# A change to a kernel

A Trainium2 kernel in raw Bass. Each change is traced through the code before it is run; then its result is given, and at the end why.

## The inputs

From the reference program:

~~~python
kernel_name = 'mk_adj_resnorm_d2_adj_r2_614c04'
~~~

The reference program's inputs, by name, type and shape:

~~~text
x: float32 [8, 1024, 128]
adj: float32 [1024, 1024]
L0_gnn_Theta1: float32 [640, 128]
L0_gnn_bias: float32 [128]
L1_gnn_W: float32 [128, 128]
L1_gnn_a_src: float32 [128, 1]
L1_gnn_a_dst: float32 [128, 1]
~~~

## The kernel

This version passes the check below.

~~~python
from contextlib import ExitStack
import concourse.bass as bass
from concourse import mybir
F32, F32R, BF16, U8 = mybir.dt.float32, mybir.dt.float32r, mybir.dt.bfloat16, mybir.dt.uint8
ALU = mybir.AluOpType
ACT = mybir.ActivationFunctionType
P = 128
B, N, F = 8, 1024, 128
K = N // P
PAIR = 2
GROUPS = B // PAIR
SLOTS = 2 * K
STEPS = PAIR * K
RING = 8
HB, MB = 2, 3
BANK = 512
HW = F + 3
PVW = F + 1
PV_PER_BANK = BANK // PVW
PV_BANKS = -(-K // PV_PER_BANK)
ALPHA, EPS, MASKED = 0.2, 1e-5, -1e30
XT_TILE, D_TILE, JUNK_TILE = 3, 5, 7
MAXES = {slot: (slot // 4, (2 * (slot % 4), 2 * (slot % 4) + 1)) for slot in range(K)}
STEPS_IN = {slot: (2 * (slot - K), 2 * (slot - K) + 1) for slot in range(K, SLOTS)}
PV_IN = {9: (0, 1), 10: (2, 3), 11: (4, 5), 12: (6, 7), 14: (8, 9, 10), 15: (11, 12, 13), SLOTS: (14, 15)}
EPI_SLOT = 13
class Signal:
    def __init__(self, sem, per, first, unit=1):
        self.sem, self.per, self.first, self.unit = sem, per, first, unit
    def level(self, t, i):
        return (t - self.first) * (self.per * self.unit) + (i + 1) * self.unit
def wait(eng, signal, t, i, up=None):
    level = signal.level(t, i)
    if up is not None:
        if not isinstance(level, int):
            register = eng.alloc_register()
            eng.reg_mov(register, level)
            level = register
        eng.wait_ge(up, 1)
    eng.wait_ge(signal.sem, level)
    if up is not None and not isinstance(level, int):
        eng.free_register(level)
def chebyshev_then_attention(nc, x, xt, adj, adjt, theta, bias, w, wt, a_src, a_dst, ident_in, out):
    with ExitStack() as ctx:
        def sb(name, shape, dt=F32):
            return ctx.enter_context(nc.sbuf_tensor(name, shape, dt))
        def sem(name):
            return ctx.enter_context(nc.semaphore(name))
        a_hi = sb("a_hi", [P, K, N], F32R)
        a_lo = sb("a_lo", [P, K, N], F32R)
        neg = sb("neg", [P, K, N], BF16)
        mask_t = sb("mask_t", [P, K, N], U8)
        y_hi = sb("y_hi", [P, K, PAIR * F], F32R)
        y_lo = sb("y_lo", [P, K, PAIR * F], F32R)
        z_hi = sb("z_hi", [P, K, PAIR * F], F32R)
        z_lo = sb("z_lo", [P, K, PAIR * F], F32R)
        xt_sb = sb("xt_sb", [P, K, PAIR, P])
        xn = sb("xn", [P, PAIR, K, F])
        xres = sb("xres", [P, PAIR, K, F])
        haug = sb("haug", [P, PAIR, K, HW])
        rows_ab = sb("rows_ab", [P, PAIR, 2, N])
        ring = sb("ring", [P, RING, N])
        ident = sb("ident", [P, P])
        t24 = sb("t24", [P, F])
        t13 = sb("t13", [P, F])
        t0 = sb("t0", [P, F])
        w_aug = sb("w_aug", [P, F + 2])
        ones = sb("ones", [P, P], F32R)
        bias_r = sb("bias_r", [P, PAIR * F], F32R)
        minus_half = sb("minus_half", [P, 2 * K])
        stats1 = sb("stats1", [P, PAIR, 6])
        mv1 = sb("mv1", [P, K, PAIR, 2])
        rstd1 = sb("rstd1", [P, K, PAIR])
        nmr1 = sb("nmr1", [P, K, PAIR])
        stats2 = sb("stats2", [P, PAIR, K, 6])
        mv2 = sb("mv2", [P, PAIR, K, 2])
        rstd2 = sb("rstd2", [P, PAIR, K])
        nmr2 = sb("nmr2", [P, PAIR, K])
        d_col = sb("d_col", [P, PAIR, K])
        d02 = sb("d02", [P, PAIR, K])
        dmax = sb("dmax", [P, K])
        logit = sb("logit", [P, K])
        m_col = sb("m_col", [P, K])
        ab_col = sb("ab_col", [P, PAIR, 2, K])
        rsum = sb("rsum", [P, PAIR, K])
        hop_ps = ctx.enter_context(nc.psum_tensor("hop_ps", [P, HB, BANK], F32))
        misc_ps = ctx.enter_context(nc.psum_tensor("misc_ps", [P, MB, BANK], F32))
        pv_ps = ctx.enter_context(nc.psum_tensor("pv_ps", [P, PV_BANKS, BANK], F32))
        d_row = nc.dram_tensor("d_row", [PAIR, P, K], F32, kind="Internal").ap()
        ab_row = nc.dram_tensor("ab_row", [PAIR, P, 2, K], F32, kind="Internal").ap()
        consts_in, theta_in = sem("consts_in"), sem("theta_in")
        a_in = [sem(f"a_in{k}") for k in range(K)]
        at_in = [sem(f"at_in{k}") for k in range(K)]
        a_hi_done, a_lo_done, neg_done, mask_done = sem("a_hi_done"), sem("a_lo_done"), sem("neg_done"), sem("mask_done")
        theta_done, wa_mm, w_done, half_done, bias_done, dve_setup = (
            sem("theta_done"), sem("wa_mm"), sem("w_done"), sem("half_done"), sem("bias_done"), sem("dve_setup"))
        xt_in = [Signal(sem(f"xt_in{c}"), 1, 0, 16) for c in range(K)]
        x_in = Signal(sem("x_in"), 1, 0, 16)
        y_mm, y_hi_done, y_lo_done = (Signal(sem(s), K, 0) for s in ("y_mm", "y_hi_done", "y_lo_done"))
        hop_mm = Signal(sem("hop_mm"), SLOTS, 0)
        z_hi_done, z_lo_done = (Signal(sem(s), K, 0) for s in ("z_hi_done", "z_lo_done"))
        x1_done, bn1_done, mv1_done, eps1_done, rstd1_done, nmr1_done, xn_done = (
            Signal(sem(s), K, 0) for s in ("x1_done", "bn1_done", "mv1_done", "eps1_done", "rstd1_done", "nmr1_done", "xn_done"))
        tr_mm, xt_ev, h_mm, h_ev = (Signal(sem(s), K, 1) for s in ("tr_mm", "xt_ev", "h_mm", "h_ev"))
        xres_in = Signal(sem("xres_in"), PAIR, 1, 16)
        d_ready, ab_ready = (Signal(sem(s), PAIR, 1) for s in ("d_ready", "ab_ready"))
        d_out, ab_out = (Signal(sem(s), PAIR, 1, 16) for s in ("d_out", "ab_out"))
        d_in = [Signal(sem(f"d_in{b}"), 1, 1, 16) for b in range(PAIR)]
        ab_in = [Signal(sem(f"ab_in{b}"), 1, 1, 16) for b in range(PAIR)]
        max_done, logit_done, m_done = Signal(sem("max_done"), STEPS, 1), Signal(sem("logit_done"), PAIR, 1), Signal(sem("m_done"), PAIR, 1)
        t2_done, z_done, exp_done, p_done, pv_mm = (
            Signal(sem(s), STEPS, 1) for s in ("t2_done", "z_done", "exp_done", "p_done", "pv_mm"))
        rsum_done, elu_done, w_sum, y_done, bn2_done, mv2_done, eps2_done, rstd2_done, nmr2_done, out_done = (
            Signal(sem(s), PAIR, 1) for s in
            ("rsum_done", "elu_done", "w_sum", "y_done", "bn2_done", "mv2_done", "eps2_done", "rstd2_done", "nmr2_done", "out_done"))
        out_stored = Signal(sem("out_stored"), PAIR, 1, 16)
        def passes(eng, one_pass):
            one_pass(0, True, False)
            with eng.Fori(1, GROUPS) as t:
                one_pass(t, True, True)
            one_pass(GROUPS, False, True)
        def misc_free(eng, t, pos, layer0_only):
            prev = pos - MB
            if prev < 0:
                wait(eng, y_lo_done, t - 1, prev + K)
            elif prev < K:
                wait(eng, xt_ev, t, prev)
            elif prev < 2 * K:
                if not layer0_only:
                    wait(eng, h_ev, t, prev - K)
            else:
                wait(eng, y_lo_done, t, prev - 2 * K)
        block = ctx.enter_context(nc.Block())
        @block.sync
        def _(sp):
            for dst, src in ((ident[:], ident_in), (w_aug[:, 0:F], w)):
                sp.dma_start(dst, src).then_inc(consts_in, 16)
            sp.dma_start(xres[:, 1, 0, :], wt).then_inc(consts_in, 16)
            sp.dma_start(xres[:, 1, 1, 0:1], a_src).then_inc(consts_in, 16)
            sp.dma_start(xres[:, 1, 1, 1:2], a_dst).then_inc(consts_in, 16)
            sp.dma_start(xres[0:1, 1, 2, :], bias).then_inc(consts_in, 16)
            sp.dma_start(xres[1:2, 1, 2, :], bias).then_inc(consts_in, 16)
            for k in range(1, K, 2):
                sp.dma_start(ring[:, k, :], adj[:, k, :]).then_inc(a_in[k], 16)
            sp.dma_start(xn[:], x[0]).then_inc(x_in.sem, 16)
            for k in range(K):
                sp.wait_ge(a_hi_done, k + 1)
                sp.wait_ge(a_lo_done, k + 1)
                sp.wait_ge(neg_done, k + 1)
                sp.dma_start(ring[:, k, :], adjt[:, k, :]).then_inc(at_in[k], 16)
            def one_pass(t, layer0, layer1):
                if not layer1:
                    return
                for b in range(PAIR):
                    wait(sp, d_ready, t, b)
                    sp.dma_start(d_row[b], d_col[:, b, :]).then_inc(d_out.sem, 16)
                    wait(sp, d_out, t, b)
                    sp.dma_start(ring[:, D_TILE + b, :],
                                 d_row[b].rearrange("(o p) k -> o (p k)", o=1).broadcast_to([P, N])).then_inc(d_in[b].sem, 16)
                def rows_to_all(b):
                    wait(sp, ab_ready, t, b)
                    sp.dma_start(ab_row[b], ab_col[:, b]).then_inc(ab_out.sem, 16)
                    wait(sp, ab_out, t, b)
                    sp.dma_start(rows_ab[:, b].rearrange("p a n -> p (a n)"),
                                 ab_row[b].rearrange("(o p) a k -> o (p a k)", o=1).broadcast_to([P, 2 * N])
                                 ).then_inc(ab_in[b].sem, 16)
                rows_to_all(0)
                wait(sp, xn_done, t - 1, K - 1)
                for b in range(PAIR):
                    sp.dma_start(xres[:, b], xn[:, b]).then_inc(xres_in.sem, 16)
                if layer0:
                    wait(sp, xres_in, t, PAIR - 1, theta_done)
                    wait(sp, tr_mm, t, K - 1)
                    sp.dma_start(xn[:], x[t]).then_inc(x_in.sem, 16)
                rows_to_all(1)
                wait(sp, out_stored, t, PAIR - 1, theta_done)
            passes(sp, one_pass)
        @block.gpsimd
        def _(pool):
            nc.gpsimd.memset(minus_half[:], -0.5).then_inc(half_done, 1)
            pool.wait_ge(half_done, 1)
            def rstd1_of(t, c):
                wait(pool, mv1_done, t, c, half_done)
                nc.gpsimd.tensor_scalar(rstd1[:, c, :], mv1[:, c, :, 1], EPS, 1.0, ALU.add, ALU.mult)
                nc.gpsimd.tensor_scalar(nmr1[:, c, :], mv1[:, c, :, 0], -1.0, 0.0, ALU.mult, ALU.add).then_inc(eps1_done.sem, 1)
                wait(pool, eps1_done, t, c)
                nc.gpsimd.tensor_tensor(rstd1[:, c, :], rstd1[:, c, :], minus_half[:, 0:PAIR], ALU.pow).then_inc(rstd1_done.sem, 1)
                wait(pool, rstd1_done, t, c)
                nc.gpsimd.tensor_tensor(nmr1[:, c, :], nmr1[:, c, :], rstd1[:, c, :], ALU.mult).then_inc(nmr1_done.sem, 1)
            def norm2_of(t, b):
                wait(pool, mv2_done, t, b, half_done)
                nc.gpsimd.tensor_scalar(rstd2[:, b], mv2[:, b, :, 1], EPS, 1.0, ALU.add, ALU.mult)
                nc.gpsimd.tensor_scalar(nmr2[:, b], mv2[:, b, :, 0], -1.0, 0.0, ALU.mult, ALU.add).then_inc(eps2_done.sem, 1)
                wait(pool, eps2_done, t, b)
                nc.gpsimd.tensor_tensor(rstd2[:, b], rstd2[:, b], minus_half[:, 0:K], ALU.pow).then_inc(rstd2_done.sem, 1)
                wait(pool, rstd2_done, t, b)
                nc.gpsimd.tensor_tensor(nmr2[:, b], nmr2[:, b], rstd2[:, b], ALU.mult).then_inc(nmr2_done.sem, 1)
                wait(pool, nmr2_done, t, b, half_done)
                for k in range(K):
                    last = nc.gpsimd.tensor_scalar(xres[:, b, k, :], xres[:, b, k, :], rstd2[:, b, k:k + 1], nmr2[:, b, k:k + 1],
                                                   ALU.mult, ALU.add)
                last.then_inc(out_done.sem, 1)
            def store(t, b):
                wait(pool, out_done, t, b, half_done)
                pool.dma_start(out[t - 1][:, b], xres[:, b]).then_inc(out_stored.sem, 16)
            def one_pass(t, layer0, layer1):
                for slot in range(SLOTS):
                    if layer0 and slot >= K:
                        rstd1_of(t, slot - K)
                    if layer1 and slot == EPI_SLOT + 1:
                        norm2_of(t, 0)
                    if layer1 and slot == EPI_SLOT + 2:
                        store(t, 0)
                if layer1:
                    norm2_of(t, 1)
                    store(t, 1)
            passes(pool, one_pass)
        @block.scalar
        def _(act):
            act.dma_start(xres[:, 0, 0:5, :], theta).then_inc(theta_in, 16)
            for c in range(K):
                act.dma_start(xt_sb[:, c], xt[0][:, c]).then_inc(xt_in[c].sem, 16)
            for k in range(0, K, 2):
                act.dma_start(ring[:, k, :], adj[:, k, :]).then_inc(a_in[k], 16)
            act.wait_ge(wa_mm, 1)
            nc.scalar.copy(w_aug[:, F:F + 2], misc_ps[:, 0, 0:2]).then_inc(w_done, 1)
            for k in range(K):
                act.wait_ge(a_in[k], 16)
                nc.scalar.copy(a_hi[:, k, :], ring[:, k, :]).then_inc(a_hi_done, 1)
            def copy_y_hi(t, c):
                wait(act, y_mm, t, c)
                if not (isinstance(t, int) and t == 0):
                    wait(act, hop_mm, t - 1, K - 1)
                nc.scalar.copy(y_hi[:, c, :], misc_ps[:, (2 * K + c) % MB, 0:PAIR * F]).then_inc(y_hi_done.sem, 1)
            def copy_z_hi(t, c):
                wait(act, hop_mm, t, c)
                if not (isinstance(t, int) and t == 0):
                    wait(act, hop_mm, t - 1, SLOTS - 1)
                nc.scalar.copy(z_hi[:, c, :], hop_ps[:, c % HB, 0:PAIR * F]).then_inc(z_hi_done.sem, 1)
            def normalise0(t, c):
                wait(act, nmr1_done, t, c)
                for b in range(PAIR):
                    last = nc.scalar.activation(xn[:, b, c, :], xn[:, b, c, :], ACT.Identity,
                                                bias=nmr1[:, c, b:b + 1], scale=rstd1[:, c, b:b + 1])
                last.then_inc(xn_done.sem, 1)
            def second_branch(t, s):
                b, k = divmod(s, K)
                if k == 0:
                    wait(act, ab_in[b], t, 0)
                if s == 0:
                    wait(act, max_done, t, STEPS - 1)
                if s >= RING:
                    wait(act, pv_mm, t, s - RING)
                nc.scalar.activation(ring[:, s % RING, :].rearrange("p (k q) -> p k q", k=K),
                                     rows_ab[:, b].rearrange("p a n -> p (a n)").rearrange("p (q a k) -> p a k q", a=2, k=K)[:, 1],
                                     ACT.Identity, bias=d02[:, b, k:k + 1], scale=1.0).then_inc(t2_done.sem, 1)
            def exp(t, s):
                wait(act, z_done, t, s)
                nc.scalar.activation(ring[:, s % RING, :], ring[:, s % RING, :], ACT.Exp).then_inc(exp_done.sem, 1)
            def elu_parts(t, b):
                wait(act, rsum_done, t, b)
                flat = rows_ab[:, b]
                for i in range(K):
                    src = pv_ps[:, i // PV_PER_BANK, (i % PV_PER_BANK) * PVW + 1:(i % PV_PER_BANK + 1) * PVW]
                    nc.scalar.activation(flat[:, 0, i * F:(i + 1) * F], src, ACT.Relu, scale=rsum[:, b, i:i + 1])
                    last = nc.scalar.activation(flat[:, 1, i * F:(i + 1) * F], src, ACT.Exp, scale=rsum[:, b, i:i + 1])
                last.then_inc(elu_done.sem, 1)
            def one_pass(t, layer0, layer1):
                if layer0 and layer1:
                    for c in range(K):
                        wait(act, hop_mm, t - 1, K + c)
                        act.dma_start(xt_sb[:, c], xt[t][:, c]).then_inc(xt_in[c].sem, 16)
                if layer1:
                    for c in range(K):
                        wait(act, tr_mm, t, c)
                        nc.scalar.copy(ring[:, XT_TILE:XT_TILE + PAIR, c * P:(c + 1) * P],
                                       misc_ps[:, c % MB, 0:PAIR * P].rearrange("p (b q) -> p b q", b=PAIR)
                                       ).then_inc(xt_ev.sem, 1)
                    for i in range(K):
                        b, half = divmod(i, K // 2)
                        wait(act, h_mm, t, i)
                        nc.scalar.copy(haug[:, b, 2 * half:2 * half + 2, 1:HW],
                                       misc_ps[:, (K + i) % MB, :].rearrange("p (e n) -> p e n", e=2)[:, :, 0:F + 2]
                                       ).then_inc(h_ev.sem, 1)
                if layer0:
                    for c in range(K):
                        copy_y_hi(t, c)
                for slot in range(SLOTS):
                    if layer1:
                        if slot == EPI_SLOT:
                            elu_parts(t, 0)
                        for s in STEPS_IN.get(slot, []):
                            if s == 0:
                                second_branch(t, 0)
                            if s + 1 < STEPS:
                                second_branch(t, s + 1)
                            exp(t, s)
                    if layer0 and slot < K:
                        copy_z_hi(t, slot)
                    if layer0 and slot > K:
                        normalise0(t, slot - K - 1)
                if layer0:
                    normalise0(t, K - 1)
                if layer1:
                    elu_parts(t, 1)
            passes(act, one_pass)
        @block.tensor
        def _(pe):
            pe.wait_ge(consts_in, 16 * 7)
            nc.tensor.matmul(misc_ps[:, 0, 0:2], xres[:, 1, 0, :], xres[:, 1, 1, 0:2], start=True, stop=True).then_inc(wa_mm, 1)
            pe.wait_ge(theta_done, 3)
            pe.wait_ge(w_done, 1)
            def transpose_x(t, c):
                wait(pe, xn_done, t - 1, c)
                misc_free(pe, t, c, False)
                for b in range(PAIR):
                    mm = nc.tensor.transpose(misc_ps[:, c % MB, b * P:(b + 1) * P], xn[:, b, c, :], ident[:])
                mm.then_inc(tr_mm.sem, 1)
            def project_h(t, i):
                b, half = divmod(i, K // 2)
                wait(pe, xt_ev, t, 2 * half + 1)
                misc_free(pe, t, K + i, False)
                for e in range(2):
                    k = 2 * half + e
                    mm = nc.tensor.matmul(misc_ps[:, (K + i) % MB, e * 256:e * 256 + F + 2],
                                          ring[:, XT_TILE + b, k * P:(k + 1) * P], w_aug[:], start=True, stop=True)
                mm.then_inc(h_mm.sem, 1)
            def project_y(t, c, layer1):
                pos = 2 * K + c
                wait(pe, xt_in[c], t, 0)
                if layer1 or c >= MB:
                    misc_free(pe, t, pos, not layer1)
                for b in range(PAIR):
                    mm = nc.tensor.matmul(misc_ps[:, pos % MB, b * F:(b + 1) * F], xt_sb[:, c, b, :], t24[:],
                                          start=True, stop=True)
                mm.then_inc(y_mm.sem, 1)
            def hop(t, slot):
                second, c = divmod(slot, K)
                hi, lo = (z_hi, z_lo) if second else (y_hi, y_lo)
                th = t0 if second else t13
                if c == 0:
                    wait(pe, z_lo_done if second else y_lo_done, t, K - 1)
                prev = slot - HB
                if prev >= K:
                    wait(pe, x1_done, t, prev - K)
                elif prev >= 0:
                    wait(pe, z_lo_done, t, prev)
                elif not (isinstance(t, int) and t == 0):
                    wait(pe, x1_done, t - 1, prev + K)
                dst = hop_ps[:, slot % HB, 0:PAIR * F]
                for k in range(K):
                    if isinstance(t, int) and slot == 0:
                        pe.wait_ge(a_lo_done, k + 1)
                        pe.wait_ge(a_hi_done, k + 1)
                    for n, (sta, mov) in enumerate(((a_hi, hi), (a_hi, lo), (a_lo, hi))):
                        last = k == K - 1 and n == 2
                        if last:
                            for b in range(PAIR):
                                nc.tensor.matmul(dst[:, b * F:(b + 1) * F], xt_sb[:, c, b, :], th[:],
                                                 start=False, stop=False)
                            if second:
                                nc.tensor.matmul(dst, ones[:], bias_r[:], start=False, stop=False)
                        mm = nc.tensor.matmul(dst, sta[:, k, c * P:(c + 1) * P], mov[:, k, :],
                                              start=(k == 0 and n == 0), stop=last)
                mm.then_inc(hop_mm.sem, 1)
            def pv(t, s):
                b, k = divmod(s, K)
                wait(pe, p_done, t, s)
                if s == K:
                    wait(pe, elu_done, t, 0)
                for i in range(K):
                    bank, at = divmod(i, PV_PER_BANK)
                    mm = nc.tensor.matmul(pv_ps[:, bank, at * PVW:(at + 1) * PVW],
                                          ring[:, s % RING, i * P:(i + 1) * P], haug[:, b, k, 0:PVW],
                                          start=(k == 0 and at == 0), stop=(k == K - 1), skip_group_check=True)
                mm.then_inc(pv_mm.sem, 1)
            def one_pass(t, layer0, layer1):
                if layer1:
                    for c in range(K):
                        transpose_x(t, c)
                    for i in range(K):
                        project_h(t, i)
                if layer0:
                    for c in range(K):
                        project_y(t, c, layer1)
                for slot in range(SLOTS):
                    if layer0:
                        hop(t, slot)
                    if layer1:
                        for s in PV_IN.get(slot, []):
                            pv(t, s)
                if layer1:
                    for s in PV_IN[SLOTS]:
                        pv(t, s)
            passes(pe, one_pass)
        @block.vector
        def _(dve):
            v = nc.vector
            chain = [0]
            def link(ins):
                chain[0] += 1
                ins.then_inc(dve_setup, 1)
                dve.wait_ge(dve_setup, chain[0])
            dve.wait_ge(theta_in, 16)
            th = xres[:, 0]
            link(v.tensor_tensor(t24[:], th[:, 2, :], th[:, 4, :], ALU.add))
            v.tensor_tensor(t0[:], th[:, 0, :], t24[:], ALU.subtract).then_inc(theta_done, 1)
            v.tensor_tensor(t13[:], th[:, 1, :], th[:, 3, :], ALU.add).then_inc(theta_done, 1)
            dve.wait_ge(theta_done, 2)
            v.tensor_scalar(t24[:], t24[:], 2.0, None, ALU.mult).then_inc(theta_done, 1)
            dve.wait_ge(consts_in, 16 * 7)
            link(v.memset(haug[:, :, :, 0:1], 1.0))
            link(v.memset(xres[:, 1, 3, :], 1.0))
            link(v.tensor_copy(ones[:], xres[:, 1, 3, :]))
            link(v.memset(xres[:, 1, 4, :], 0.0))
            link(v.tensor_copy(bias_r[:, 0:F], xres[:, 1, 4, :]))
            link(v.tensor_copy(bias_r[:, F:2 * F], xres[:, 1, 4, :]))
            two = slice(0, 2)
            link(v.tensor_copy(bias_r[two, 0:F], xres[two, 1, 2, :]))
            link(v.tensor_tensor(xres[two, 1, 3, :], xres[two, 1, 2, :], bias_r[two, 0:F].bitcast(F32), ALU.subtract))
            link(v.tensor_scalar(xres[two, 1, 4, :], bias_r[two, 0:F].bitcast(F32), ident[two, 0:1], None, ALU.mult))
            for b in range(PAIR):
                link(v.scalar_tensor_tensor(bias_r[two, b * F:(b + 1) * F], xres[two, 1, 3, :], ident[two, 1:2],
                                            xres[two, 1, 4, :], ALU.mult, ALU.add))
            def split_a(k):
                dve.wait_ge(a_in[k], 16)
                v.tensor_scalar(neg[:, k, :], ring[:, k, :], 0.0, MASKED, ALU.is_le, ALU.mult).then_inc(dve_setup, 1)
                chain[0] += 1
                dve.wait_ge(a_hi_done, k + 1)
                v.tensor_tensor(a_lo[:, k, :], ring[:, k, :], a_hi[:, k, :].bitcast(F32), ALU.subtract).then_inc(a_lo_done, 1)
                diag = ring[:, k, k * P:(k + 1) * P]
                dve.wait_ge(a_lo_done, k + 1)
                link(v.tensor_tensor(diag, diag, ident[:], ALU.add))
                v.tensor_scalar(neg[:, k, k * P:(k + 1) * P], diag, 0.0, MASKED, ALU.is_le, ALU.mult).then_inc(neg_done, 1)
            def mask_of(k):
                dve.wait_ge(at_in[k], 16)
                link(v.tensor_scalar(mask_t[:, k, :], ring[:, k, :], 0.0, None, ALU.is_gt))
                diag = ring[:, k, k * P:(k + 1) * P]
                link(v.tensor_tensor(diag, diag, ident[:], ALU.add))
                v.tensor_scalar(mask_t[:, k, k * P:(k + 1) * P], diag, 0.0, None, ALU.is_gt).then_inc(mask_done, 1)
            def sub_y_lo(t, c):
                wait(dve, y_hi_done, t, c)
                v.tensor_tensor(y_lo[:, c, :], misc_ps[:, (2 * K + c) % MB, 0:PAIR * F], y_hi[:, c, :].bitcast(F32),
                                ALU.subtract).then_inc(y_lo_done.sem, 1)
            def sub_z_lo(t, c):
                wait(dve, z_hi_done, t, c)
                v.tensor_tensor(z_lo[:, c, :], hop_ps[:, c % HB, 0:PAIR * F], z_hi[:, c, :].bitcast(F32),
                                ALU.subtract).then_inc(z_lo_done.sem, 1)
            def residual0(t, c):
                if c == 0:
                    wait(dve, x_in, t, 0)
                wait(dve, hop_mm, t, K + c)
                v.scalar_tensor_tensor(xn[:, :, c, :], hop_ps[:, c % HB, 0:PAIR * F].rearrange("p (b f) -> p b f", b=PAIR),
                                       0.0, xn[:, :, c, :], ALU.max, ALU.add).then_inc(x1_done.sem, 1)
                wait(dve, x1_done, t, c)
                for b in range(PAIR):
                    last = v.bn_stats(stats1[:, b, :], xn[:, b, c, :])
                last.then_inc(bn1_done.sem, 1)
                wait(dve, bn1_done, t, c, theta_done)
                for b in range(PAIR):
                    last = v.bn_aggr(mv1[:, c, b, :], stats1[:, b, :])
                last.then_inc(mv1_done.sem, 1)
            def d_columns(t, b):
                wait(dve, h_ev, t, (b + 1) * K // 2 - 1)
                v.tensor_copy(d_col[:, b, :], haug[:, b, :, F + 2])
                v.tensor_scalar(d02[:, b, :], haug[:, b, :, F + 2], ALPHA, None, ALU.mult).then_inc(d_ready.sem, 1)
            def masked_max(t, b, k):
                if k == 0:
                    wait(dve, d_in[b], t, 0, theta_done)
                v.tensor_tensor_reduce(ring[:, JUNK_TILE, :].rearrange("p (k q) -> p k q", k=K),
                                       neg[:, k, :].rearrange("p (k q) -> p k q", k=K),
                                       ring[:, D_TILE + b, :].rearrange("p (q k) -> p k q", k=K),
                                       1.0, 4 * MASKED, ALU.add, ALU.max, dmax[:, k:k + 1]).then_inc(max_done.sem, 1)
                wait(dve, max_done, t, b * K + k, theta_done)
            def ab_columns(t, b):
                s = haug[:, b, :, F + 1]
                v.tensor_tensor(logit[:], s, dmax[:], ALU.add).then_inc(logit_done.sem, 1)
                wait(dve, logit_done, t, b)
                v.scalar_tensor_tensor(m_col[:], logit[:], ALPHA, logit[:], ALU.mult, ALU.max).then_inc(m_done.sem, 1)
                wait(dve, m_done, t, b)
                v.tensor_tensor(ab_col[:, b, 0, :], s, m_col[:], ALU.subtract)
                v.scalar_tensor_tensor(ab_col[:, b, 1, :], s, ALPHA, m_col[:], ALU.mult, ALU.subtract).then_inc(ab_ready.sem, 1)
            def exponent(t, s):
                b, k = divmod(s, K)
                if k == 0:
                    wait(dve, ab_in[b], t, 0)
                wait(dve, t2_done, t, s)
                tile = ring[:, s % RING, :].rearrange("p (k q) -> p k q", k=K)
                v.scalar_tensor_tensor(tile, rows_ab[:, b].rearrange("p a n -> p (a n)").rearrange("p (q a k) -> p a k q", a=2, k=K)[:, 0],
                                       haug[:, b, k, F + 2:F + 3], tile, ALU.add, ALU.max).then_inc(z_done.sem, 1)
            def mask_p(t, s):
                wait(dve, exp_done, t, s)
                v.scalar_tensor_tensor(ring[:, s % RING, :], ring[:, s % RING, :], 1.0, mask_t[:, s % K, :],
                                       ALU.min, ALU.mult).then_inc(p_done.sem, 1)
            def row_sums(t, b):
                wait(dve, pv_mm, t, (b + 1) * K - 1)
                for bank in range(PV_BANKS):
                    lo, hi = bank * PV_PER_BANK, min(K, (bank + 1) * PV_PER_BANK)
                    last = v.reciprocal(rsum[:, b, lo:hi], pv_ps[:, bank, 0:(hi - lo - 1) * PVW + 1:PVW])
                last.then_inc(rsum_done.sem, 1)
            def residual1(t, b):
                wait(dve, elu_done, t, b)
                wait(dve, xres_in, t, PAIR - 1)
                y = xres[:, b].rearrange("p k f -> p (k f)")
                v.scalar_tensor_tensor(y, rows_ab[:, b, 1, :], 1.0, y, ALU.min, ALU.add).then_inc(w_sum.sem, 1)
                wait(dve, w_sum, t, b)
                v.scalar_tensor_tensor(y, rows_ab[:, b, 0, :], -1.0, y, ALU.add, ALU.add).then_inc(y_done.sem, 1)
                wait(dve, y_done, t, b)
                for k in range(K):
                    last = v.bn_stats(stats2[:, b, k, :], xres[:, b, k, :])
                last.then_inc(bn2_done.sem, 1)
                wait(dve, bn2_done, t, b, theta_done)
                for k in range(K):
                    last = v.bn_aggr(mv2[:, b, k, :], stats2[:, b, k, :])
                last.then_inc(mv2_done.sem, 1)
            for k in range(K):
                split_a(k)
            def one_pass(t, layer0, layer1):
                if layer1:
                    for b in range(PAIR):
                        d_columns(t, b)
                if layer0:
                    for c in range(K):
                        sub_y_lo(t, c)
                if layer0 and not layer1:
                    for k in range(K):
                        mask_of(k)
                for slot in range(SLOTS):
                    if layer1:
                        if slot in MAXES:
                            b, blocks = MAXES[slot]
                            for k in blocks:
                                masked_max(t, b, k)
                            if blocks[-1] == K - 1:
                                ab_columns(t, b)
                        if slot == EPI_SLOT:
                            row_sums(t, 0)
                        for s in STEPS_IN.get(slot, []):
                            exponent(t, s)
                            if s:
                                mask_p(t, s - 1)
                        if slot == EPI_SLOT + 1:
                            residual1(t, 0)
                    if layer0:
                        if slot < K:
                            sub_z_lo(t, slot)
                        else:
                            residual0(t, slot - K)
                if layer1:
                    mask_p(t, STEPS - 1)
                    row_sums(t, 1)
                    residual1(t, 1)
            passes(dve, one_pass)
def kernel(**inputs):
    import numpy as np
    import concourse.bacc as bacc
    from concourse.bass_utils import run_bass_kernel_spmd
    x, adj = np.asarray(inputs["x"]), np.asarray(inputs["adj"])
    theta, w = np.asarray(inputs["L0_gnn_Theta1"]), np.asarray(inputs["L1_gnn_W"])
    blocks = theta.shape[0] // F
    by_block = lambda a: a.reshape(P, K, P, K).transpose(0, 1, 3, 2).reshape(P, K, N)
    laid = {
        "x": x.reshape(GROUPS, PAIR, P, K, F).transpose(0, 2, 1, 3, 4),
        "xt": x.reshape(GROUPS, PAIR, P, K, F).transpose(0, 4, 3, 1, 2),
        "adj": by_block(adj),
        "adjt": by_block(adj.T),
        "theta": theta.reshape(blocks, F, F).transpose(1, 0, 2),
        "bias": np.asarray(inputs["L0_gnn_bias"]).reshape(1, F),
        "w": w,
        "wt": w.T,
        "a_src": np.asarray(inputs["L1_gnn_a_src"]),
        "a_dst": np.asarray(inputs["L1_gnn_a_dst"]),
        "ident_in": np.eye(P, dtype=np.float32),
    }
    laid = {name: np.ascontiguousarray(a) for name, a in laid.items()}
    nc = bacc.Bacc("TRN2", target_bir_lowering=False, num_devices=1)
    aps = {name: nc.dram_tensor(f"in_{name}", a.shape, mybir.dt.from_np(a.dtype), kind="ExternalInput").ap()
           for name, a in laid.items()}
    out = nc.dram_tensor("out_0", [GROUPS, P, PAIR, K, F], F32, kind="ExternalOutput").ap()
    chebyshev_then_attention(nc, out=out, **aps)
    r = run_bass_kernel_spmd(nc, [{f"in_{name}": a for name, a in laid.items()}], core_ids=[0])
    got = np.asarray(r.results[0]["out_0"])
    return got.reshape(GROUPS, P, PAIR, K, F).transpose(0, 2, 1, 3, 4).reshape(B, N, F)
~~~

## The check

Each version is built for the chip and then run in the instruction-level simulator with its race detector on. The run must end, and the outputs must be finite and agree with the reference within bounds. A version can fail by a data race, a semaphore race, a deadlock, NaN or inf, wrong values, a read of memory that it has not written, or a refusal by the build. The simulator fills memory that was never written with NaN and refuses most reads of bytes that still belong to an earlier tile.

## Change 1, to the kernel above

~~~diff
--- before.py
+++ after.py
@@ -20,7 +20,7 @@
 PV_BANKS = -(-K // PV_PER_BANK)
 ALPHA, EPS, MASKED = 0.2, 1e-5, -1e30
 XT_TILE, D_TILE, JUNK_TILE = 3, 5, 7
-MAXES = {slot: (slot // 4, (2 * (slot % 4), 2 * (slot % 4) + 1)) for slot in range(K)}
+MAXES = {1: (0, (0, 1)), 2: (0, (2, 3)), 3: (0, (4, 5)), 4: (0, (6, 7)), 5: (1, (0, 1, 2)), 6: (1, (3, 4, 5)), 7: (1, (6, 7))}
 STEPS_IN = {slot: (2 * (slot - K), 2 * (slot - K) + 1) for slot in range(K, SLOTS)}
 PV_IN = {9: (0, 1), 10: (2, 3), 11: (4, 5), 12: (6, 7), 14: (8, 9, 10), 15: (11, 12, 13), SLOTS: (14, 15)}
 EPI_SLOT = 13
@@ -119,20 +119,19 @@
             with eng.Fori(1, GROUPS) as t:
                 one_pass(t, True, True)
             one_pass(GROUPS, False, True)
-        def misc_free(eng, t, pos, layer0_only):
+        def misc_free(eng, t, pos, layer0):
             prev = pos - MB
-            if prev < 0:
-                wait(eng, y_lo_done, t - 1, prev + K)
-            elif prev < K:
-                wait(eng, xt_ev, t, prev)
-            elif prev < 2 * K:
-                if not layer0_only:
-                    wait(eng, h_ev, t, prev - K)
-            else:
-                wait(eng, y_lo_done, t, prev - 2 * K)
+            if prev >= 2 * K:
+                wait(eng, h_ev, t, prev - 2 * K)
+            elif prev >= K:
+                wait(eng, xt_ev, t, prev - K)
+            elif prev >= 0 and layer0:
+                wait(eng, y_lo_done, t, prev)
         block = ctx.enter_context(nc.Block())
         @block.sync
         def _(sp):
+            for k in range(K):
+                sp.dma_start(ring[:, k, :], adj[:, k, :]).then_inc(a_in[k], 16)
             for dst, src in ((ident[:], ident_in), (w_aug[:, 0:F], w)):
                 sp.dma_start(dst, src).then_inc(consts_in, 16)
             sp.dma_start(xres[:, 1, 0, :], wt).then_inc(consts_in, 16)
@@ -140,8 +139,6 @@
             sp.dma_start(xres[:, 1, 1, 1:2], a_dst).then_inc(consts_in, 16)
             sp.dma_start(xres[0:1, 1, 2, :], bias).then_inc(consts_in, 16)
             sp.dma_start(xres[1:2, 1, 2, :], bias).then_inc(consts_in, 16)
-            for k in range(1, K, 2):
-                sp.dma_start(ring[:, k, :], adj[:, k, :]).then_inc(a_in[k], 16)
             sp.dma_start(xn[:], x[0]).then_inc(x_in.sem, 16)
             for k in range(K):
                 sp.wait_ge(a_hi_done, k + 1)
@@ -220,18 +217,16 @@
             act.dma_start(xres[:, 0, 0:5, :], theta).then_inc(theta_in, 16)
             for c in range(K):
                 act.dma_start(xt_sb[:, c], xt[0][:, c]).then_inc(xt_in[c].sem, 16)
-            for k in range(0, K, 2):
-                act.dma_start(ring[:, k, :], adj[:, k, :]).then_inc(a_in[k], 16)
-            act.wait_ge(wa_mm, 1)
-            nc.scalar.copy(w_aug[:, F:F + 2], misc_ps[:, 0, 0:2]).then_inc(w_done, 1)
-            for k in range(K):
+            def split_a_hi(k):
                 act.wait_ge(a_in[k], 16)
                 nc.scalar.copy(a_hi[:, k, :], ring[:, k, :]).then_inc(a_hi_done, 1)
+            for k in range(K // 2):
+                split_a_hi(k)
             def copy_y_hi(t, c):
                 wait(act, y_mm, t, c)
                 if not (isinstance(t, int) and t == 0):
                     wait(act, hop_mm, t - 1, K - 1)
-                nc.scalar.copy(y_hi[:, c, :], misc_ps[:, (2 * K + c) % MB, 0:PAIR * F]).then_inc(y_hi_done.sem, 1)
+                nc.scalar.copy(y_hi[:, c, :], misc_ps[:, c % MB, 0:PAIR * F]).then_inc(y_hi_done.sem, 1)
             def copy_z_hi(t, c):
                 wait(act, hop_mm, t, c)
                 if not (isinstance(t, int) and t == 0):
@@ -243,6 +238,7 @@
                     last = nc.scalar.activation(xn[:, b, c, :], xn[:, b, c, :], ACT.Identity,
                                                 bias=nmr1[:, c, b:b + 1], scale=rstd1[:, c, b:b + 1])
                 last.then_inc(xn_done.sem, 1)
+                act.dma_start(xt_sb[:, c], xt[(t + 1) % GROUPS][:, c]).then_inc(xt_in[c].sem, 16)
             def second_branch(t, s):
                 b, k = divmod(s, K)
                 if k == 0:
@@ -266,25 +262,26 @@
                     last = nc.scalar.activation(flat[:, 1, i * F:(i + 1) * F], src, ACT.Exp, scale=rsum[:, b, i:i + 1])
                 last.then_inc(elu_done.sem, 1)
             def one_pass(t, layer0, layer1):
-                if layer0 and layer1:
+                if layer0:
                     for c in range(K):
-                        wait(act, hop_mm, t - 1, K + c)
-                        act.dma_start(xt_sb[:, c], xt[t][:, c]).then_inc(xt_in[c].sem, 16)
+                        copy_y_hi(t, c)
+                        if not layer1 and c >= K // 2:
+                            split_a_hi(c)
+                    if not layer1:
+                        act.wait_ge(wa_mm, 1)
+                        nc.scalar.copy(w_aug[:, F:F + 2], pv_ps[:, 0, 0:2]).then_inc(w_done, 1)
                 if layer1:
                     for c in range(K):
                         wait(act, tr_mm, t, c)
                         nc.scalar.copy(ring[:, XT_TILE:XT_TILE + PAIR, c * P:(c + 1) * P],
-                                       misc_ps[:, c % MB, 0:PAIR * P].rearrange("p (b q) -> p b q", b=PAIR)
+                                       misc_ps[:, (K + c) % MB, 0:PAIR * P].rearrange("p (b q) -> p b q", b=PAIR)
                                        ).then_inc(xt_ev.sem, 1)
                     for i in range(K):
                         b, half = divmod(i, K // 2)
                         wait(act, h_mm, t, i)
                         nc.scalar.copy(haug[:, b, 2 * half:2 * half + 2, 1:HW],
-                                       misc_ps[:, (K + i) % MB, :].rearrange("p (e n) -> p e n", e=2)[:, :, 0:F + 2]
+                                       misc_ps[:, (2 * K + i) % MB, :].rearrange("p (e n) -> p e n", e=2)[:, :, 0:F + 2]
                                        ).then_inc(h_ev.sem, 1)
-                if layer0:
-                    for c in range(K):
-                        copy_y_hi(t, c)
                 for slot in range(SLOTS):
                     if layer1:
                         if slot == EPI_SLOT:
@@ -307,62 +304,62 @@
         @block.tensor
         def _(pe):
             pe.wait_ge(consts_in, 16 * 7)
-            nc.tensor.matmul(misc_ps[:, 0, 0:2], xres[:, 1, 0, :], xres[:, 1, 1, 0:2], start=True, stop=True).then_inc(wa_mm, 1)
+            nc.tensor.matmul(pv_ps[:, 0, 0:2], xres[:, 1, 0, :], xres[:, 1, 1, 0:2], start=True, stop=True).then_inc(wa_mm, 1)
             pe.wait_ge(theta_done, 3)
-            pe.wait_ge(w_done, 1)
-            def transpose_x(t, c):
+            def transpose_x(t, c, layer0):
                 wait(pe, xn_done, t - 1, c)
-                misc_free(pe, t, c, False)
-                for b in range(PAIR):
-                    mm = nc.tensor.transpose(misc_ps[:, c % MB, b * P:(b + 1) * P], xn[:, b, c, :], ident[:])
+                misc_free(pe, t, K + c, layer0)
+                for b in range(PAIR):
+                    mm = nc.tensor.transpose(misc_ps[:, (K + c) % MB, b * P:(b + 1) * P], xn[:, b, c, :], ident[:])
                 mm.then_inc(tr_mm.sem, 1)
             def project_h(t, i):
                 b, half = divmod(i, K // 2)
                 wait(pe, xt_ev, t, 2 * half + 1)
-                misc_free(pe, t, K + i, False)
+                misc_free(pe, t, 2 * K + i, True)
                 for e in range(2):
                     k = 2 * half + e
-                    mm = nc.tensor.matmul(misc_ps[:, (K + i) % MB, e * 256:e * 256 + F + 2],
+                    mm = nc.tensor.matmul(misc_ps[:, (2 * K + i) % MB, e * 256:e * 256 + F + 2],
                                           ring[:, XT_TILE + b, k * P:(k + 1) * P], w_aug[:], start=True, stop=True)
                 mm.then_inc(h_mm.sem, 1)
-            def project_y(t, c, layer1):
-                pos = 2 * K + c
+            def project_y(t, c):
                 wait(pe, xt_in[c], t, 0)
-                if layer1 or c >= MB:
-                    misc_free(pe, t, pos, not layer1)
-                for b in range(PAIR):
-                    mm = nc.tensor.matmul(misc_ps[:, pos % MB, b * F:(b + 1) * F], xt_sb[:, c, b, :], t24[:],
+                misc_free(pe, t, c, True)
+                for b in range(PAIR):
+                    mm = nc.tensor.matmul(misc_ps[:, c % MB, b * F:(b + 1) * F], xt_sb[:, c, b, :], t24[:],
                                           start=True, stop=True)
                 mm.then_inc(y_mm.sem, 1)
-            def hop(t, slot):
-                second, c = divmod(slot, K)
+            def hop(t, first, together):
+                second = first >= K
                 hi, lo = (z_hi, z_lo) if second else (y_hi, y_lo)
                 th = t0 if second else t13
-                if c == 0:
-                    wait(pe, z_lo_done if second else y_lo_done, t, K - 1)
-                prev = slot - HB
+                prev = first - HB
                 if prev >= K:
                     wait(pe, x1_done, t, prev - K)
                 elif prev >= 0:
                     wait(pe, z_lo_done, t, prev)
                 elif not (isinstance(t, int) and t == 0):
                     wait(pe, x1_done, t - 1, prev + K)
-                dst = hop_ps[:, slot % HB, 0:PAIR * F]
                 for k in range(K):
-                    if isinstance(t, int) and slot == 0:
+                    if first % K == 0:
+                        wait(pe, z_lo_done if second else y_lo_done, t, k)
+                    if isinstance(t, int) and first == 0:
+                        pe.wait_ge(a_hi_done, k + 1)
                         pe.wait_ge(a_lo_done, k + 1)
-                        pe.wait_ge(a_hi_done, k + 1)
-                    for n, (sta, mov) in enumerate(((a_hi, hi), (a_hi, lo), (a_lo, hi))):
-                        last = k == K - 1 and n == 2
-                        if last:
-                            for b in range(PAIR):
-                                nc.tensor.matmul(dst[:, b * F:(b + 1) * F], xt_sb[:, c, b, :], th[:],
-                                                 start=False, stop=False)
-                            if second:
-                                nc.tensor.matmul(dst, ones[:], bias_r[:], start=False, stop=False)
-                        mm = nc.tensor.matmul(dst, sta[:, k, c * P:(c + 1) * P], mov[:, k, :],
-                                              start=(k == 0 and n == 0), stop=last)
-                mm.then_inc(hop_mm.sem, 1)
+                    for slot in range(first, first + together):
+                        c = slot % K
+                        dst = hop_ps[:, slot % HB, 0:PAIR * F]
+                        for n, (sta, mov) in enumerate(((a_hi, hi), (a_hi, lo), (a_lo, hi))):
+                            last = k == K - 1 and n == 2
+                            if last:
+                                for b in range(PAIR):
+                                    nc.tensor.matmul(dst[:, b * F:(b + 1) * F], xt_sb[:, c, b, :], th[:],
+                                                     start=False, stop=False)
+                                if second:
+                                    nc.tensor.matmul(dst, ones[:], bias_r[:], start=False, stop=False)
+                            mm = nc.tensor.matmul(dst, sta[:, k, c * P:(c + 1) * P], mov[:, k, :],
+                                                  start=(k == 0 and n == 0), stop=last)
+                        if k == K - 1:
+                            mm.then_inc(hop_mm.sem, 1)
             def pv(t, s):
                 b, k = divmod(s, K)
                 wait(pe, p_done, t, s)
@@ -375,17 +372,20 @@
                                           start=(k == 0 and at == 0), stop=(k == K - 1), skip_group_check=True)
                 mm.then_inc(pv_mm.sem, 1)
             def one_pass(t, layer0, layer1):
-                if layer1:
+                if layer0:
                     for c in range(K):
-                        transpose_x(t, c)
+                        project_y(t, c)
+                if layer1:
+                    pe.wait_ge(w_done, 1)
+                    for c in range(K):
+                        transpose_x(t, c, layer0)
                     for i in range(K):
                         project_h(t, i)
-                if layer0:
-                    for c in range(K):
-                        project_y(t, c, layer1)
                 for slot in range(SLOTS):
-                    if layer0:
-                        hop(t, slot)
+                    if layer0 and not layer1 and slot == 0:
+                        hop(t, 0, HB)
+                    elif layer0 and (layer1 or slot >= HB):
+                        hop(t, slot, 1)
                     if layer1:
                         for s in PV_IN.get(slot, []):
                             pv(t, s)
@@ -422,14 +422,13 @@
             for b in range(PAIR):
                 link(v.scalar_tensor_tensor(bias_r[two, b * F:(b + 1) * F], xres[two, 1, 3, :], ident[two, 1:2],
                                             xres[two, 1, 4, :], ALU.mult, ALU.add))
-            def split_a(k):
-                dve.wait_ge(a_in[k], 16)
-                v.tensor_scalar(neg[:, k, :], ring[:, k, :], 0.0, MASKED, ALU.is_le, ALU.mult).then_inc(dve_setup, 1)
-                chain[0] += 1
+            def split_a_lo(k):
                 dve.wait_ge(a_hi_done, k + 1)
                 v.tensor_tensor(a_lo[:, k, :], ring[:, k, :], a_hi[:, k, :].bitcast(F32), ALU.subtract).then_inc(a_lo_done, 1)
+            def neg_of(k):
+                dve.wait_ge(a_lo_done, k + 1)
+                link(v.tensor_scalar(neg[:, k, :], ring[:, k, :], 0.0, MASKED, ALU.is_le, ALU.mult))
                 diag = ring[:, k, k * P:(k + 1) * P]
-                dve.wait_ge(a_lo_done, k + 1)
                 link(v.tensor_tensor(diag, diag, ident[:], ALU.add))
                 v.tensor_scalar(neg[:, k, k * P:(k + 1) * P], diag, 0.0, MASKED, ALU.is_le, ALU.mult).then_inc(neg_done, 1)
             def mask_of(k):
@@ -440,7 +439,7 @@
                 v.tensor_scalar(mask_t[:, k, k * P:(k + 1) * P], diag, 0.0, None, ALU.is_gt).then_inc(mask_done, 1)
             def sub_y_lo(t, c):
                 wait(dve, y_hi_done, t, c)
-                v.tensor_tensor(y_lo[:, c, :], misc_ps[:, (2 * K + c) % MB, 0:PAIR * F], y_hi[:, c, :].bitcast(F32),
+                v.tensor_tensor(y_lo[:, c, :], misc_ps[:, c % MB, 0:PAIR * F], y_hi[:, c, :].bitcast(F32),
                                 ALU.subtract).then_inc(y_lo_done.sem, 1)
             def sub_z_lo(t, c):
                 wait(dve, z_hi_done, t, c)
@@ -513,19 +512,22 @@
                 for k in range(K):
                     last = v.bn_aggr(mv2[:, b, k, :], stats2[:, b, k, :])
                 last.then_inc(mv2_done.sem, 1)
-            for k in range(K):
-                split_a(k)
+            for k in range(K // 2):
+                split_a_lo(k)
             def one_pass(t, layer0, layer1):
-                if layer1:
-                    for b in range(PAIR):
-                        d_columns(t, b)
                 if layer0:
                     for c in range(K):
                         sub_y_lo(t, c)
-                if layer0 and not layer1:
-                    for k in range(K):
-                        mask_of(k)
+                        if not layer1 and c >= K // 2:
+                            split_a_lo(c)
+                if layer1:
+                    for b in range(PAIR):
+                        d_columns(t, b)
                 for slot in range(SLOTS):
+                    if layer0 and slot < K:
+                        sub_z_lo(t, slot)
+                    if layer0 and not layer1:
+                        (neg_of if slot < K else mask_of)(slot % K)
                     if layer1:
                         if slot in MAXES:
                             b, blocks = MAXES[slot]
@@ -541,11 +543,8 @@
                                 mask_p(t, s - 1)
                         if slot == EPI_SLOT + 1:
                             residual1(t, 0)
-                    if layer0:
-                        if slot < K:
-                            sub_z_lo(t, slot)
-                        else:
-                            residual0(t, slot - K)
+                    if layer0 and slot >= K:
+                        residual0(t, slot - K)
                 if layer1:
                     mask_p(t, STEPS - 1)
                     row_sums(t, 1)
~~~

### Trace

1. The hunks, in order.
- `MAXES`: slots 1 to 7 replace 0 to 7; touches `dmax`, `max_done`, ring tile 7.
- `misc_free`: positions become y 0-7, transposes 8-15, h 16-23 over three `misc_ps` banks.
- SP: all eight `adj` loads go first on SP; ACT loses its four.
- ACT: the `w_aug` copy reads `pv_ps` after the y loop; half of `a_hi` moves into that loop.
- `normalise0`: issues the next `xt_sb[:, c]` load; the loads at pass start go.
- PE: `wa_mm` goes into `pv_ps`; y precedes the transposes; `w_done` is awaited later; `hop` takes two slots together in pass 0.
- DVE: `split_a` becomes `split_a_lo` and `neg_of`; `mask_of` moves to slots 8-15; `sub_z_lo` precedes the maxes.

2. `MAXES` yields blocks 0-7 for b=0 (slots 1-4), then 0-7 for b=1 (slots 5-7). The level `b * K + k` runs 0 to 15 in order. `blocks[-1] == K - 1` holds at slots 4 and 7, so `ab_columns` runs once per b. b=1 overwrites `dmax` only after `wait(dve, logit_done, t, b)` for b=0. `max_done` reaches its full count before slot 8, where ACT's `s == 0` wait needs it.

3. Banks of `misc_ps`. For c=0..2, `misc_free(pe, t, c, True)` has prev below 0 and waits for nothing. Does project_y overwrite a bank still being read? In pass 0 the banks are fresh. At t=1 the last users are y 5, 6, 7 in banks 2, 0, 1; PE's first hop in pass 0 waited `y_lo_done` through k=7, which follows ACT's `y_hi` reads. At t=2 the last users are h positions 21-23 in banks 0, 1, 2, read by ACT under `h_ev`. PE's last `pv` of pass 1 waited `p_done` 15, which DVE signals after `d_columns` waited `h_ev` index 7. The chain closes it.

4. Later positions: y c=3 waits `y_lo_done` 0; y c=7 waits index 4. Transpose c=0 at position 8 has prev 5 and waits `y_lo_done` 5; c=3 has prev 8 and waits `xt_ev` 0. h i=0 at position 16 has prev 13 and waits `xt_ev` 5; i=3 waits `h_ev` 0; i=7 waits `h_ev` 4. Each prev is the same bank (difference 3). In pass 4, with layer0 false, transposes 0-2 skip, and the previous users are pass 3's h, closed by the p_done chain above. Readers use `c % MB`, `(K + c) % MB` and `(2 * K + i) % MB`, matching the writers.

5. `xt_sb` prefetch. ACT in `normalise0(t, c)` waited `nmr1_done` c, behind `mv1_done`, behind `wait(dve, hop_mm, t, K + c)`. Slot K+c is the last reader of `xt_sb[:, c]`, so the overwrite is ordered. Count: one initial load plus one per layer-0 pass. `project_y(1, 0)` needs 32, and two loads make 32; at t=3 it needs 64, and the initial load plus passes 0, 1, 2 make 64. Can a later load fill an earlier wait? No, since each load follows PE's use of the preceding one. Pass 3 loads `xt[0]` (index 4 % 4) that nobody reads, within bounds. At a loop t the index is an expression with a modulo; the printed lines do not show how the builder lowers it.

6. `wa_mm` in `pv_ps[:, 0, 0:2]`: ACT waits `wa_mm`, copies to `w_aug`, increments `w_done`. PE waits `w_done` before pass 1's transposes, hence before `project_h` reads `w_aug` and before `pv` rewrites bank 0. `pv` s=0 uses start=True, which the Trainium skill says clears the written bits over the bank, so the old result leaves nothing behind. ACT is the reader, and it may read PSUM.

7. Joint hop in pass 0: slots 0 and 1 use banks 0 and 1, so the open groups do not share a zero region. At each k PE waits `y_lo_done` k, `a_hi_done` k+1 and `a_lo_done` k+1. `hop_mm` is incremented for slot 0 and then slot 1 at k=7. Slot 2 waits `z_lo_done` 0. Slot 8 waits `z_lo_done` 6, then index k before each `z` block, index 7 at k=7. Later passes take slot 0 alone with `x1_done` 6 of the previous pass, slot 1 with index 7. No wait is missing.

8. Pass 0 deadlock: ACT makes `a_hi` 0-3, DVE `a_lo` 0-3 after its setup. PE runs y; ACT copies y 4 and then `a_hi` 4; DVE subtracts y 4 and then `a_lo` 4. None of these needs a hop. PE's k=4 waits are met in turn. `neg_of(0)` follows `sub_z_lo(0, 0)`, so hops already run. SP's `adjt` load 0 waits `neg_done`, and `mask_of(0)` comes at slot 8. Acyclic.

9. Ring tile k in pass 0: the diagonal is edited after `a_lo_done` k+1 and the linked `neg` read. SP then waits `a_hi_done`, `a_lo_done`, `neg_done` before replacing it. Removal of `chain[0] += 1` goes with its unlinked increment, so counts still agree. The final `mask_of(7)` write has no direct wait, but `residual0(0, 7)` follows on DVE and waits its own later `x1_done`. ACT's tile 3 and 4 writes in pass 1 follow `normalise0(0, 7)`, behind that residual.

10. Pass t of the loop: DVE now does `sub_y_lo` before `d_columns`, ACT y before transposes, PE likewise; the three orders agree. ACT's `copy_y_hi` keeps its wait on `hop_mm` of t-1 index 7, protecting `y_hi` and, through `y_hi_done`, `y_lo`. Act writes tiles 3-4 after `tr_mm`, which follows the previous pass's `pv`. `x[t]` still waits `tr_mm` 7 before overwriting `xn`. Slot 8's `residual0` needs that load, issued without needing slot 8.

11. The riskiest new access is project_y's unguarded write to banks 0-2 in loop passes, closed at t=1 by the `y_lo_done` waits of pass 0's hop and later by `wait(pe, p_done, t, s)` over `wait(dve, h_ev, ...)`. The prefetch is closed by `wait(dve, hop_mm, t, K + c)`. No fault was found; the modulo index and the final unread load leave a small doubt. The forecast is a pass.

Verdict before the run: it passes the check (chance of passing: 86 in 100).

### Result

The version failed with a semaphore race.

~~~text
SemaphoreRace: The program ends on core 0 but no engine of the core is ordered after these semaphore increments. Wait for each on core 0 before the program ends (a plain Pool drain also waits for Pool's own DMAs):
  semaphore $128 xt_in0: Activation (I-738) (incremented it to 80)
  semaphore $129 xt_in1: Activation (I-756) (incremented it to 80)
  semaphore $130 xt_in2: Activation (I-774) (incremented it to 80)
  semaphore $131 xt_in3: Activation (I-794) (incremented it to 80)
  semaphore $132 xt_in4: Activation (I-835) (incremented it to 80)
  semaphore $133 xt_in5: Activation (I-855) (incremented it to 80)
  semaphore $134 xt_in6: Activation (I-871) (incremented it to 80)
  semaphore $135 xt_in7: Activation (I-879) (incremented it to 80)
~~~

## Trying a fix

The message says that the program ends with no engine ordered after the increments that bring `xt_in0` to `xt_in7` to 80; the issuer in each line is Activation. Each semaphore gets 16 from the initial load and 16 from `normalise0` in each of passes 0 to 3, which is 5 * 16 = 80. The last reader is `project_y(3, c)`, whose level is 3 * 16 + 16 = 64. Pass 4 has `layer0` false, so nothing waits for 80. The change's `act.dma_start(xt_sb[:, c], xt[(t + 1) % GROUPS]...)` set this off. Pass 3 is an iteration of the `Fori` body, so a Python condition cannot drop its load. The repair can supply a wait for level `(GROUPS, 0)` on all eight semaphores. Placed after `passes(act, one_pass)`, it keeps the prefetch. No other added DMA lacks its wait.

~~~diff
--- before.py
+++ after.py
@@ -302,4 +302,6 @@
                     elu_parts(t, 1)
             passes(act, one_pass)
+            for c in range(K):
+                wait(act, xt_in[c], GROUPS, 0)
         @block.tensor
         def _(pe):
~~~

`xt_in[c].level(GROUPS, 0)` is the integer 4 * 16 + 16 = 80, exactly the final count, so each wait can be met and orders Activation after the last load before the program ends. The loads depend on no later work, so no deadlock arises. The remaining risk is a fault that shows only after the end-of-program check, such as wrong values from the modulo index. The traced positions and banks agree, so a pass is likely. Chance of passing: 93 in 100.

The patched version passed the check.

The pass confirms that awaiting level 80 on all eight semaphores clears the message; the patched version was not run on a chip. The patch cures the fault and keeps the prefetch, while the unread `xt[0]` load of pass 3 stays. The try's "The last reader is `project_y(3, c)`" is false: that call is the last waiter on `xt_in[c]`, and the last reader of `xt_sb[:, c]` is slot K+c of `hop` in pass 3.

## Why change 1 failed

The rule that decides the case comes from the message: some engine has to be ordered after each DMA's semaphore increment before the program ends, whether or not the loaded data is read.

In the earlier kernel the reload ran only under `layer0 and layer1`, t = 1 to 3, so `project_y(3, c)` awaited the last load.

Harm on a chip is not run and not settled. The data is unread, but the Trainium skill's page "DMA: Bandwidth & Descriptors" asks for a dedicated semaphore, at 0 on first DMA use and awaited at multiples of 16.

The trace in hindsight. Step 5 stopped short. It noted "Pass 3 loads `xt[0]` (index 4 % 4) that nobody reads, within bounds" and counted the waits only up to 64 at t=3. It asked whether a later load could fill an earlier wait, but not whether the fifth increment meets any wait at all. The printed code had the answer: `passes` ends with `one_pass(GROUPS, False, True)`, where PE skips `project_y`. The SP code showed the habit of closing DMA semaphores, with `wait(sp, out_stored, t, PAIR - 1, theta_done)` at the end of its pass.

Step 11 mentioned "the final unread load" as a small doubt but weighed it too lightly, and so forecast a pass. It also called the prefetch closed by `wait(dve, hop_mm, t, K + c)`, which orders each load behind the last reader of the old data but leaves the completion of the pass 3 load without a wait.

The bank, hop and `w_aug` steps are consistent with the patched version passing, since the patch touches none of those lines.

To carry over. When a change adds or moves a DMA's semaphore increment, such as that of a prefetch, count the increments over all passes against the waits on that semaphore, and check that some engine is ordered after the last one before the program ends, even where it belongs to a load whose data nobody reads.
